# Two-layer conditioned transformer block with full, shifted-window and cross attention

A Trainium2 kernel in raw Bass, and a series of changes to it. Each change is traced through the code, then its result is given.

The kernel runs two layers over two batches of 512 tokens: layer 0 attends over all tokens with queries and keys split into three bf16 parts, and layer 1 attends inside 64-token windows of the shifted sequence. The PE does every matmul and transpose into six PSUM rooms, whose order of use is precomputed in `TURN`; `open_room`, `filled`, `read_room` and `freed` turn that order into counts on the `full` and `free` semaphores. ScalarE computes exponentials and copies rooms out, VectorE does norms, maxima and divisions, and GpSimd builds constants, pads weights and scales the output weights by their gates. The SP queue loads weights and moves the split parts and the row maxima through DMAs, each of which adds 16 to a semaphore.

## The inputs

The reference program's inputs, by name, type and shape:

~~~text
x: float32 [2, 512, 128]
cond_1024: float32 [2, 128]
ctx_1024: float32 [2, 77, 128]
L0_xcond_W_mod: float32 [128, 768]
L0_xcond_b_mod: float32 [768]
L0_xcond_W_qkv: float32 [128, 384]
L0_xcond_b_qkv: float32 [384]
L0_xcond_W_proj: float32 [128, 128]
L0_xcond_b_proj: float32 [128]
L0_xcond_W_qc: float32 [128, 128]
L0_xcond_b_qc: float32 [128]
L0_xcond_W_kvc: float32 [128, 256]
L0_xcond_b_kvc: float32 [256]
L0_xcond_W_cproj: float32 [128, 128]
L0_xcond_b_cproj: float32 [128]
L0_xcond_W_mlp1: float32 [128, 512]
L0_xcond_b_mlp1: float32 [512]
L0_xcond_W_mlp2: float32 [512, 128]
L0_xcond_b_mlp2: float32 [128]
L1_xcond_w_ada: float32 [128, 1152]
L1_xcond_b_ada: float32 [1152]
L1_xcond_w_qkv: float32 [128, 384]
L1_xcond_b_qkv: float32 [384]
L1_xcond_w_so: float32 [128, 128]
L1_xcond_b_so: float32 [128]
L1_xcond_w_q: float32 [128, 128]
L1_xcond_b_q: float32 [128]
L1_xcond_w_kv: float32 [128, 256]
L1_xcond_b_kv: float32 [256]
L1_xcond_w_co: float32 [128, 128]
L1_xcond_b_co: float32 [128]
L1_xcond_w_m1: float32 [128, 1024]
L1_xcond_b_m1: float32 [1024]
L1_xcond_w_m2: float32 [512, 128]
L1_xcond_b_m2: float32 [128]
~~~

## The kernel

This version passes the check below. Parts that the changes do not touch are left out, as marked.

~~~python
from contextlib import ExitStack
import numpy as np
import concourse.bass as bass
from concourse import mybir
ALU = mybir.AluOpType
ACT = mybir.ActivationFunctionType
F32 = mybir.dt.float32
BF16 = mybir.dt.bfloat16
AX_X = mybir.AxisListType.X
B, N, C, S = 2, 512, 128, 77
H, D = 16, 8
P = 128
NT = N // P
SHIFT, WIN = 32, 64
SCALE = float(np.float32(1.0) / np.sqrt(np.float32(D)))
EPS = 1e-6
BIG = 3.0e38
ROWS = 9 * D
G = 4
NG = H // G
HH = 8
HEADS = B * H
UNITS = B * NG * NT
LOOK = G + 3
STEPS = HEADS + LOOK + 2
T_OUT = UNITS // B + LOOK + 2
WINDOWS = "S0 S1 V0 S2 V1 T0 S3 V2 T1 S4 V3 T2 S5 V4 T3 oT S6 V5 T4 out S7 T5 lnT qc".split()
WINDOWS_LATE = {0: ("V6",), 1: ("V7", "T6"), 2: ("T7",)}
NQ, HALF = 4, 256
ARRIVE = ({"oT": -1, "out": 1, "lnT": 3, "qc": 5}, {"oT": 2, "out": 3, "lnT": 4, "qc": 5})
HALVES = B * NT * 2
QUAD = 32
SLOTS, DV = 16, D + 1
MODS = (6, 9)
HID = 512
NC_ = HID // P
VECS = {}
# ... lines 38 to 44 left out
NV = _at
WIDE = ["L0_b_qkv", "L0_b_proj", "L0_b_kvc", "L0_b_cproj", "L0_b_mlp2",
        "L1_b_qkv", "L1_b_so", "L1_b_kv", "L1_b_co", "L1_b_m2"]
WIDE_ROW = [VECS["L0_b_qkv"] + 2, VECS["L0_b_proj"], VECS["L0_b_kvc"] + 1, VECS["L0_b_cproj"], VECS["L0_b_mlp2"],
            VECS["L1_b_qkv"] + 2, VECS["L1_b_so"], VECS["L1_b_kv"] + 1, VECS["L1_b_co"], VECS["L1_b_m2"]]
BV, BVC = (0, 5), (2, 7)
OUTS = [("wproj", 1, 1, (0, 2)), ("wcproj", 1, 3, None), ("wmlp2", NC_, 4, (0, 5)),
        ("wso", 1, 6, (1, 2)), ("wco", 1, 8, (1, 5)), ("wm2", NC_, 9, (1, 8))]
GATES = [(0, 2), (0, 5), (1, 2), (1, 5), (1, 8)]
def rooms_in_turns():
    ring = {"M": ["M0", "M1"], "X": ["X0", "X1"], "W": ["W0", "W1"], "Y": ["X0", "X1", "M1"]}
    count, used, turn = {kind: 0 for kind in ring}, {}, {}
    def use(kind, *key):
        if kind in ring:
            room = ring[kind][count[kind] % len(ring[kind])]
            count[kind] += 1
        else:
            room = kind
        turn[key] = (room, used.get(room, 0))
        used[room] = used.get(room, 0) + 1
# ... lines 65 to 68 left out
    for layer in range(2):
# ... lines 70 to 91 left out
        if layer == 0:
# ... lines 93 to 96 left out
            for t in range(STEPS):
# ... lines 98 to 101 left out
                    if q < 2 and 0 <= t - LOOK < UNITS:
                        use("W", "sT", 0, t - LOOK, q)
                    if q == 1 and t % G == 0 and 1 <= t // G <= B * NG:
                        use("Y", "mT", 0, t // G - 1)
                    if q == 2 and j % NT == 0 and 0 <= j < UNITS:
                        use("M0", "pv", 0, j // NT)
                if t == 1:
                    use("M0", "mods", 1)
                elif t < 4:
                    use("M0", "gates", max(t - 1, 0))
                if j > 0 and j % NT == 0:
                    use("Y", "pvT", 0, j // NT - 1)
                for at, key in ((T_OUT, ("oT", 0, 0)), (T_OUT + 2, ("out", 0, 0)),
                                (T_OUT + 5, ("lnT", 1, 0)), (T_OUT + 7, ("qc", 0, 0))):
                    if t == at:
                        use("Y", *key)
# ... lines 118 to 167 left out
TURN = rooms_in_turns()
def build(nc, ins, out):
    with ExitStack() as ctx:
        def sb(name, shape, dt=F32):
            return ctx.enter_context(nc.sbuf_tensor(name, shape, dt))
        def sem(name):
            return ctx.enter_context(nc.semaphore(name))
        def each(name, n=B):
            return [sem(f"{name}{i}") for i in range(n)]
        bank = {"X0": 0, "X1": 1, "W0": 2, "W1": 4, "M0": 6, "M1": 7}
        psum = ctx.enter_context(nc.psum_tensor("psum", [P, 8 * 512], F32))
        full = {r: sem(f"full_{r}") for r in bank}
        free = {r: sem(f"free_{r}") for r in bank}
        def room(*key):
            r, _ = TURN[key]
            return psum[:, 512 * bank[r]:512 * (bank[r] + (2 if key[0] in ("sT", "sc", "maxw") else 1))]
        def row_groups(ps):
            return ps.rearrange("p (j n) -> p j n", j=2)[:, :, 0:HALF]
        def open_room(pe, *key):
            r, t = TURN[key]
            if t:
                pe.wait_ge(free[r], t)
            return room(*key)
        def filled(ins_, *key):
            ins_.then_inc(full[TURN[key][0]], 1)
        def read_room(eng, *key):
            r, t = TURN[key]
            eng.wait_ge(full[r], t + 1)
            return room(*key)
        def freed(ins_, *key):
            ins_.then_inc(free[TURN[key][0]], 1)
        def wait_full(eng, *key):
            r, t = TURN[key]
            eng.wait_ge(full[r], t + 1)
        def wait_read(eng, *key):
            r, t = TURN[key]
            eng.wait_ge(free[r], t + 1)
        x = sb("x", [P, B, NT, C])
        ctxt = sb("ctxt", [S, B, C])
# ... lines 207 to 210 left out
        W = {}
# ... lines 212 to 229 left out
        gb = sb("gb", [P, len(OUTS), B, C])
        for o, (name, chunks, _, gate) in enumerate(OUTS):
            for b in range(B):
                gw[o, b] = sb(f"gw{o}", [P, chunks * C]) if gate and b else W[name]
        ident = sb("ident", [P, P])
        blank = sb("blank", [P, 2 * DV])
        own_row = sb("own_row", [P, NQ])
        not_max = sb("not_max", [P, 1])
        mask16 = sb("mask16", [P, H])
        krow = sb("krow", [1, 3 * P], BF16)
        negbig = sb("negbig", [P, 1])
        minus_half = sb("minus_half", [P, NT])
        half_tanh = sb("half_tanh", [P, B])
        silu2 = sb("silu2", [P, B])
# ... lines 244 to 267 left out
        QS = [sb(f"QS{b}", [P, H, N], BF16) for b in range(B)]
        KS = [sb(f"KS{b}", [P, H, N], BF16) for b in range(B)]
        QF, KF = [KS[n][:, :, :].rearrange("p h t -> p (h t)").bitcast(F32)
                  .rearrange("p (b c t) -> p b c t", b=B, c=NQ) for n in range(2)]
        V = sb("V", [P, B, NT, H, DV])
        old = QS[1][:, :, :].rearrange("p h t -> p (h t)").bitcast(F32)
        VW = old[:, 0:B * NT * H * 2 * DV].rearrange("p (b i h w e) -> p b i h w e", b=B, i=NT, h=H, w=2)
# ... lines 275 to 297 left out
        scr_q = nc.dram_tensor("scr_q", [B, 3 * D, H * N], BF16, kind="Internal").ap()
        scr_k = nc.dram_tensor("scr_k", [B, 5, D, H * N], BF16, kind="Internal").ap()
# ... lines 300 to 350 left out
        steps = [(b, i) for b in range(B) for i in range(NT)]
        def load_x(eng, b):
            eng.dma_start(x[:, b, 0:NT - 1, :], ins["x"][b, SHIFT:SHIFT + (NT - 1) * P, :]
                          .rearrange("(i p) c -> p i c", p=P)).then_inc(s_x[b], 16)
            eng.dma_start(x[0:P - SHIFT, b, NT - 1, :], ins["x"][b, SHIFT + (NT - 1) * P:N, :]).then_inc(s_x[b], 16)
            eng.dma_start(x[P - SHIFT:P, b, NT - 1, :], ins["x"][b, 0:SHIFT, :]).then_inc(s_x[b], 16)
        def load_w(eng, name, key):
            src = ins[key]
            dst = W[name][:, :]
            if src.shape[0] != P:
                src = src.rearrange("(c p) n -> p c n", p=P)
                dst = dst.rearrange("p (c n) -> p c n", n=C)
            eng.dma_start(dst, src).then_inc(s_w[name], 16)
        def load_vecs(eng, loaded, *names):
            for name in names:
                if name == "cond":
                    src, rows = ins["cond_1024"], B
                else:
                    src = ins[name[:2] + "_xcond" + name[2:]].rearrange("(r c) -> r c", c=C)
                    rows = src.shape[0]
                eng.dma_start(vecs[VECS[name]:VECS[name] + rows, :], src).then_inc(loaded, 16)
        def scratch_out(sp, b):
            sp.wait_ge(s_parts[b], 2)
            sp.dma_start(scr_q[b].rearrange("(j d) (h t) -> (d h) j t", j=3, h=H),
                         qp[:, b, :, :]).then_inc(s_scr[b], 16)
            for first, n in ((0, 3), (3, 2)):
                sp.dma_start(scr_k[b, first:first + n].rearrange("i d (h t) -> (d h) i t", h=H),
                             kp[:, b, 0:n, :]).then_inc(s_scr[b], 16)
        def stack_in(sp, b, g):
            sp.wait_ge(s_scr[b], 48)
            w = G * N
            rows = scr_q[b][:, g * w:(g + 1) * w]
            sp.dma_start(QS[b][0:ROWS, G * g:G * (g + 1), :].rearrange("r h t -> r (h t)"),
                         bass.AP(rows.tensor, rows.offset, [[H * N, 3 * D], [0, 3], [1, w]])
                         ).then_inc(s_stack[b][g], 16)
            rows = scr_k[b].rearrange("p d n -> (p d) n")[0:3 * D, g * w:(g + 1) * w]
            sp.dma_start(KS[b][0:ROWS, G * g:G * (g + 1), :].rearrange("r h t -> r (h t)"),
                         bass.AP(rows.tensor, rows.offset, [[H * N, 3 * D], [D * H * N, 3], [1, w]])
                         ).then_inc(s_stack[b][g], 16)
        def max_rows(sp, b, h0, nh, k, slot, sem_, done):
            sp.wait_ge(s_ms, done)
            n = nh * NT
            for j in range(3):
                sp.dma_start(QS[b][ROWS + j:ROWS + j + 1, h0:h0 + nh, :].rearrange("j h (i t) -> j (h i) t", t=P),
                             mparts[0:n, slot, j, :]).then_inc(sem_, 16)
        def window_max_rows(sp, b):
            wait_read(sp, "mT", 1, b)
            for j in range(NQ):
                sp.dma_start(QF[QUAD * j + D:QUAD * j + DV, b, :, :].rearrange("o c (i t) -> o (c i) t", t=P),
                             mneg[H * j:H * (j + 1), b, :]).then_inc(s_mwrow[b], 16)
        def pv_done(eng, k):
            n, kt = divmod(k, NT)
            if kt == NT - 1:
                wait_full(eng, "pv", 0, n)
            else:
                eng.wait_ge(s_pvd, n * (NT - 1) + kt + 1)
        def constant_rows(sp):
            sp.wait_ge(s_const, 7)
            for b in range(B):
                for r in range(3):
                    sp.dma_start(KS[b][ROWS + r:ROWS + r + 1, :, :].rearrange("r h (i t) -> r (h i) t", t=P),
                                 krow[:, r * P:(r + 1) * P].unsqueeze(1).broadcast_to([1, H * NT, P]))\
                        .then_inc(s_konst, 16)
        @block.sync
        def _(sp):
# ... lines 416 to 420 left out
            for name, key in (("wkv0", "W_kvc"), ("wproj", "W_proj"), ("wqc0", "W_qc"), ("wcproj", "W_cproj"),
                              ("wmlp1", "W_mlp1"), ("wmlp2", "W_mlp2")):
                load_w(sp, name, "L0_xcond_" + key)
            for name, key in (("wkv1", "w_kv"), ("wmod1", "w_ada"), ("wqkv1", "w_qkv")):
                load_w(sp, name, "L1_xcond_" + key)
            constant_rows(sp)
            scratch_out(sp, 0)
            for g in range(NG):
                stack_in(sp, 0, g)
            for n, (b, g) in enumerate(groups):
                max_rows(sp, b, G * g, G, n, n % 2, s_mrow[n % 2], 3 * (n + 1))
                if n == 0:
                    scratch_out(sp, 1)
                if n < NG:
                    stack_in(sp, 1, n)
                if n == NG:
                    for name, key in (("wso", "w_so"), ("wqc1", "w_q"), ("wco", "w_co"), ("wm1", "w_m1"),
                                      ("wm2", "w_m2")):
                        load_w(sp, name, "L1_xcond_" + key)
            for b in range(B):
                window_max_rows(sp, b)
            for b in range(B):
# ... lines 443 to 449 left out
        def _(pool):
            load_vecs(pool, s_vecs1, *(name for name in VECS if name[:2] == "L1"))
            pool.memset(ident[:, :], 0.0).then_inc(s_const, 1)
            pool.memset(mask16[:, :], 1.0).then_inc(s_const, 1)
            pool.wait_ge(s_const, 2)
            pool.affine_select(out=ident[:, :], in_=ident[:, :], compare_op=ALU.not_equal, fill=1.0, base=0,
                               pattern=[[-1, P]], channel_multiplier=1).then_inc(s_ident, 1)
            pool.affine_select(out=mask16[:, :], in_=mask16[:, :], compare_op=ALU.is_ge, fill=0.0, base=0,
                               pattern=[[-D, H]], channel_multiplier=1).then_inc(s_const, 1)
            pool.wait_ge(s_const, 3)
            pool.affine_select(out=mask16[:, :], in_=mask16[:, :], compare_op=ALU.is_ge, fill=0.0, base=D - 1,
                               pattern=[[D, H]], channel_multiplier=-1).then_inc(s_const, 1)
            pool.memset(own_row[:, :], 1.0).then_inc(s_const, 1)
            pool.wait_ge(s_const, 5)
            pool.affine_select(out=own_row[:, :], in_=own_row[:, :], compare_op=ALU.not_equal, fill=0.0, base=-D,
                               pattern=[[-QUAD, NQ]], channel_multiplier=1).then_inc(s_const, 1)
            pool.memset(krow[:, :], 1.0).then_inc(s_const, 1)
            pool.memset(vecsF[:, :, :, D:DV], 1.0).then_inc(s_fz, 1)
            pool.memset(vecsF[:, :, :, DV:QUAD], 0.0).then_inc(s_fz, 1)
            pool.memset(V[:, :, :, :, D:DV], 1.0).then_inc(s_ones, 1)
            pool.memset(vc[:, :, :, :, D:DV], 1.0).then_inc(s_ones, 1)
            def ln_rstd(n, b):
                pool.wait_ge(s_ve[b], n + 1)
                pool.tensor_tensor(rstd[:, b, :], vareps[:, b, :], minus_half[:, 0:NT], ALU.pow).then_inc(s_rstd[b], 1)
            def permute_qk():
                pool.wait_ge(s_w["wqkv0"], 16)
                for n in range(2):
                    pool.tensor_copy(wqk[:, n * C:(n + 1) * C].rearrange("p (d h) -> p d h", h=H),
                                     W["wqkv0"][:, n * C:(n + 1) * C].rearrange("p (h d) -> p d h", d=D))\
                        .then_inc(s_wqk, 1)
            def spread_qk():
                pool.wait_ge(s_w["wqkv1"], 16)
                for n in range(2):
                    pool.memset(wqkF[:, n, :, :, D:QUAD], 0.0).then_inc(s_wqk, 1)
                    pool.tensor_copy(wqkF[:, n, :, :, 0:D], W["wqkv1"][:, n * C:(n + 1) * C]
                                     .rearrange("p (c j d) -> p c j d", c=NQ, j=NQ)).then_inc(s_wqk, 1)
            def window_v_blanks():
                pool.wait_ge(s_blank, 3)
                pool.tensor_copy(VW.rearrange("p b i h w e -> p (b i h) (w e)"),
                                 blank[:, :].unsqueeze(1).broadcast_to([P, B * NT * H, 2 * DV])).then_inc(s_vwz, 1)
            def split_k(b):
                wait_read(pool, "qkv", 0, b, "k")
                pool.tensor_tensor(res[:, b, 1, :], kf[:, b, :], kp[:, b, 0, :], ALU.subtract).then_inc(s_kres[b], 1)
                pool.wait_ge(s_kmid[b], 1)
                pool.tensor_tensor(kp[:, b, 2, :], res[:, b, 1, :], kp[:, b, 1, :], ALU.subtract)\
                    .then_inc(s_parts[b], 1)
            def gate_outputs():
                for n, (name, chunks, row, gate) in enumerate(OUTS):
                    pool.wait_ge(s_w[name], 16)
                    for b in reversed(range(B)):
                        if gate:
                            gk = GATES.index(gate) * B + b
                            wait_read(pool, "gates", gk // 4)
                            if b == 0:
                                pool.wait_ge(s_gw[n], chunks + 1)
                            for c in range(chunks):
                                pool.tensor_tensor(gw[n, b][:, c * C:(c + 1) * C], W[name][:, c * C:(c + 1) * C],
                                                   gates[:, gk, :], ALU.mult).then_inc(s_gw[n], 1)
                            wait_read(pool, "wide", row // 4)
                            pool.tensor_tensor(gb[:, n, b, :], wide[:, row, :], gates[:, gk, :], ALU.mult)\
                                .then_inc(s_gw[n], 1)
                        else:
                            wait_read(pool, "wide", row // 4)
                            pool.tensor_copy(gb[:, n, b, :], wide[:, row, :]).then_inc(s_gw[n], 1)
            def gw_done(n):
                return B * (OUTS[n][1] * (1 if OUTS[n][3] else 0) + 1)
            def add_bias(n, b):
                pool.wait_ge(s_gw[n], gw_done(n))
                pool.wait_ge(s_hat[b], n + 1)
                pool.tensor_tensor(x[:, b, :, :], x[:, b, :, :],
                                   gb[:, n, b, :].unsqueeze(1).broadcast_to([P, NT, C]), ALU.add)\
                    .then_inc(s_xb[b], 1)
            def ctx_blocks(layer):
                pool.wait_ge(s_const, 4)
                wait_read(pool, "kc", layer)
                if layer:
                    wait_read(pool, "out", 1, B - 1)
                for b in range(B):
                    pool.tensor_tensor(kblk[:, b, :, :], kcT[:, layer, b, :].unsqueeze(1).broadcast_to([P, H, S]),
                                       mask16[:, :].unsqueeze(2).broadcast_to([P, H, S]), ALU.mult)\
                        .then_inc(s_kblk, 1)
# ... lines 531 to 543 left out
            for n in (1, 2):
                for b in range(B):
                    ln_rstd(n, b)
                    add_bias(n, b)
                    if n == 1 and b == 0:
                        wait_full(pool, "pv", 0, B * NG - 1)
                        window_v_blanks()
            for b in range(B):
# ... lines 552 to 557 left out
            for e in range(HALVES):
# ... lines 559 to 563 left out
                pool.tensor_tensor(diff[:, k, :].rearrange("p (h s) -> p h s", s=S),
                                   sc[:, k, :].rearrange("p (h s) -> p h s", s=S),
                                   top[:, k, :, 0:1].broadcast_to([P, HH, S]), ALU.subtract).then_inc(s_diff, 1)
                pool.wait_ge(s_ex, HALVES + 2 * (e + 1))
                pool.tensor_tensor(pr[:, k, :], pr[:, k, :], taken[:, k, :], ALU.mult).then_inc(s_pr, 1)
                if e == ARRIVE[1]["out"]:
                    ln_rstd(4, 1)
# ... lines 571 to 578 left out
        def _(act):
            load_vecs(act, s_vecs, "cond", *(name for name in VECS if name[:2] == "L0"))
            wait_read(act, "vecs")
            act.activation(half_tanh[:, :], cols[:, VECS["cond"]:NV], ACT.Tanh, scale=0.5).then_inc(s_ht, 1)
            def ln_out(n, b):
# ... lines 584 to 594 left out
            def k_out(b):
                ps = read_room(act, "qkv", 0, b, "k")
                c = VECS["L0_b_qkv"] + 1
                act.activation(kf[:, b, :], ps, ACT.Identity, bias=cols_dh[:, c:c + 1])
                freed(act.activation(kp[:, b, 0, :], ps, ACT.Identity, bias=cols_dh[:, c:c + 1]), "qkv", 0, b, "k")
            def k_mid(b):
                act.wait_ge(s_kres[b], 1)
                act.activation(kp[:, b, 1, :], res[:, b, 1, :], ACT.Copy).then_inc(s_kmid[b], 1)
            def window_k_out(b):
                r = VECS["L1_b_qkv"] + 1
                for c in range(NQ):
                    ps = read_room(act, "qkv", 1, b, "k", c)
                    freed(act.activation(KF[:, b, c, :], ps, ACT.Identity, bias=colsF[:, c, r:r + 1]),
                          "qkv", 1, b, "k", c)
            def exp_sT(u):
                if u >= 2:
                    pv_done(act, u - 2)
                for half in range(2):
                    ps = read_room(act, "sT", 0, u, half)
                    freed(act.activation(pT[:, u % 2, 1024 * half:1024 * (half + 1)], ps, ACT.Exp),
                          "sT", 0, u, half)
            def exp_window(u):
                if u >= 2:
                    wait_full(act, "pv", 1, u - 2)
                for half in range(2):
                    ps = row_groups(read_room(act, "sT", 1, u, half))
                    freed(act.activation(pT[:, u % 2, N * half:N * (half + 1)].rearrange("p (j n) -> p j n", j=2),
                                         ps, ACT.Exp), "sT", 1, u, half)
            def pv_out(kind, layer, n):
                ps = read_room(act, kind, layer, n)
                if n >= 2:
                    wait_full(act, kind + "T", layer, n - 2)
                wide_ = HALF if (kind, layer) == ("pv", 1) else N
                freed(act.activation(oraw[:, n % 2, 0:wide_], ps[:, 0:wide_], ACT.Copy), kind, layer, n)
            def oT_out(m, b):
                ps = read_room(act, "oT", m, b)
                ins_ = act.activation(oT[:, b, :], ps, ACT.Copy)
                freed(ins_, "oT", m, b)
# ... lines 633 to 753 left out
        def _(dve):
            state = {"rden": 0, "ms": 0}
            def ln_stats(n, b):
# ... lines 757 to 768 left out
                dve.wait_ge(s_mv[b], n + 1)
                dve.tensor_scalar(vareps[:, b, :], mv[:, b, :, 1], EPS, None, ALU.add).then_inc(s_ve[b], 1)
            def ln_norm(n, b):
                dve.wait_ge(s_rstd[b], n + 1)
                for i in range(NT):
                    last = dve.tensor_scalar(xhat[:, b, i, :], x[:, b, i, :], mv[:, b, i, 0:1], rstd[:, b, i:i + 1],
                                             ALU.subtract, ALU.mult)
                last.then_inc(s_hat[b], 1)
# ... lines 777 to 784 left out
                dve.wait_ge(s_qsplit[b], 1)
                dve.tensor_copy(qp[:, b, 1, :], res[:, b, 0, :]).then_inc(s_qsplit[b], 1)
                dve.wait_ge(s_qsplit[b], 2)
                dve.tensor_tensor(qp[:, b, 2, :], res[:, b, 0, :], qp[:, b, 1, :], ALU.subtract)\
                    .then_inc(s_parts[b], 1)
            def window_q_out(b):
                if b == 0:
                    dve.wait_ge(s_blank, 5)
                r = VECS["L1_b_qkv"]
                for c in range(NQ):
                    ps = read_room(dve, "qkv", 1, b, "q", c)
                    freed(dve.tensor_scalar(QF[:, b, c, :], ps, colsF[:, c, r:r + 1], SCALE, ALU.add, ALU.mult),
                          "qkv", 1, b, "q", c)
            def window_v_out(b):
# ... lines 799 to 808 left out
            def v_out(b):
# ... lines 810 to 818 left out
                freed(ins_, "qkv", layer, b, "v")
            def split_max(n, rows, key):
                k = state["ms"]
                slot = n % 2
                ps = read_room(dve, *key)[0:rows, 0:P]
                if n >= 2:
                    dve.wait_ge(s_mrow[slot], 48 * (n // 2))
                dve.tensor_scalar(mparts[0:rows, slot, 0, :], ps, -1.0, None, ALU.mult).then_inc(s_ms, 1)
                dve.wait_ge(s_ms, k + 1)
                ins_ = dve.scalar_tensor_tensor(out=mres[0:rows, :], in0=ps, scalar=-1.0,
                                                in1=mparts[0:rows, slot, 0, :], op0=ALU.mult, op1=ALU.subtract)
                freed(ins_, *key)
                wait_read(dve, *key)
                dve.tensor_copy(mparts[0:rows, slot, 1, :], mres[0:rows, :]).then_inc(s_ms, 1)
                dve.wait_ge(s_ms, k + 2)
                dve.tensor_tensor(mparts[0:rows, slot, 2, :], mres[0:rows, :], mparts[0:rows, slot, 1, :],
                                  ALU.subtract).then_inc(s_ms, 1)
                state["ms"] = k + 3
            def divide(key, dst, ni, nh):
                ps = read_room(dve, *key).rearrange("p (i h e) -> p i h e", i=ni, e=QUAD)
                k = state["rden"]
# ... lines 840 to 845 left out
            def o_view(b, i0, ni, h0, nh):
                return o[:, b, i0:i0 + ni, D * h0:D * (h0 + nh)].rearrange("p i (h d) -> p i h d", d=D)
            def residual(n, b):
                ps = read_room(dve, "out", n, b)
                dve.wait_ge(s_xb[b], n + 1)
                ins_ = dve.tensor_tensor(x[:, b, :, :], ps.rearrange("p (i c) -> p i c", c=C), x[:, b, :, :], ALU.add)
                freed(ins_, "out", n, b)
            def mod_out(layer):
                ps = read_room(dve, "mods", layer)
                c = VECS["L0_b_mod" if layer == 0 else "L1_b_ada"]
                k = MODS[layer]
                freed(dve.tensor_tensor(mod[layer][:, :, :], ps[:, 0:B * k].rearrange("p (k b) -> p k b", b=B),
                                        cols[:, c:c + k].unsqueeze(2).broadcast_to([P, k, B]), ALU.add),
                      "mods", layer)
                wait_read(dve, "mods", layer)
                scales = mod[layer][:, :, :].rearrange("p (k t) b -> p k t b", t=3)[:, :, 1, :]
                dve.tensor_scalar(scales, scales, 1.0, None, ALU.add).then_inc(s_mod, 1)
            dve.memset(negbig[:, :], -BIG).then_inc(s_nb, 1)
            dve.memset(minus_half[:, :], -0.5).then_inc(s_mh, 1)
            dve.memset(blank[:, :], 0.0).then_inc(s_blank, 1)
            for b in range(B):
                ln_stats(0, b)
            dve.wait_ge(s_blank, 1)
            for w in range(2):
                dve.memset(blank[w * WIN:(w + 1) * WIN, DV * w + D:DV * (w + 1)], 1.0).then_inc(s_blank, 1)
            dve.wait_ge(s_ctx, 16)
            for c in range(B):
# ... lines 873 to 876 left out
            dve.wait_ge(s_cst, 2 * B)
            dve.tensor_scalar(cve[:, :], cmv[:, :, 1], EPS, None, ALU.add).then_inc(s_cst, 1)
            dve.wait_ge(s_vecs, 16 * sum(name[:2] != "L1" for name in VECS))
            dve.wait_ge(s_vecs1, 16 * sum(name[:2] == "L1" for name in VECS))
            dve.tensor_copy(vecs_dh[:, :].rearrange("r (d h) -> r d h", h=H),
                            vecs[:, :].rearrange("r (h d) -> r d h", d=D)).then_inc(s_dh, 1)
            dve.tensor_copy(vecsF[:, :, :, 0:D],
                            vecs[:, :].rearrange("r (c j d) -> r c j d", c=NQ, j=NQ)).then_inc(s_dh, 1)
            for b in range(B):
                ln_norm(0, b)
            ps = read_room(dve, "vecs")
            dve.tensor_copy(cols[:, :], ps[:, 0:NV])
            dve.tensor_copy(cols_dh[:, :], ps[:, 64:64 + NV])
            freed(dve.tensor_copy(colsF[:, :, :], ps[:, 128:128 + 64 * NQ].rearrange("p (c r) -> p c r", c=NQ)[:, :, 0:NV]),
                  "vecs")
            dve.wait_ge(s_const, 6)
            dve.tensor_reduce(not_max[:, :], own_row[:, :], AX_X, ALU.min).then_inc(s_blank, 1)
            dve.wait_ge(s_blank, 4)
            wait_read(dve, "vecs")
            r = VECS["L1_b_qkv"]
            dve.tensor_scalar(colsF[:, :, r], colsF[:, :, r], not_max[:, 0:1], None, ALU.mult).then_inc(s_blank, 1)
            dve.wait_ge(s_ht, 1)
            dve.scalar_tensor_tensor(out=silu2[:, :], in0=half_tanh[:, :], scalar=1.0, in1=cols[:, VECS["cond"]:NV],
                                     op0=ALU.add, op1=ALU.mult).then_inc(s_sil, 1)
            dve.wait_ge(s_sil, 1)
            dve.tensor_scalar(silu_c[:, :], silu2[:, :], 0.5, None, ALU.mult).then_inc(s_sil, 1)
            mod_out(0)
            def qc_out(layer, b):
                c = VECS["L0_b_qc" if layer == 0 else "L1_b_q"]
                ps = read_room(dve, "qc", layer, b)
                freed(dve.tensor_scalar(qf[:, b, :], ps, cols[:, c:c + 1], SCALE, ALU.add, ALU.mult), "qc", layer, b)
# ... lines 908 to 925 left out
            def gate_mul(b, c):
                v = VECS["L1_b_m1"] + NC_ + c
                ps = read_room(dve, "mlpb", b, c)
                wait_read(dve, "mlp", 1, b, c)
                freed(dve.scalar_tensor_tensor(out=gT[:, b, c, :], in0=ps[:, 0:N], scalar=cols[:, v:v + 1],
                                               in1=sa[b][c % 2], op0=ALU.add, op1=ALU.mult), "mlpb", b, c)
            for layer in range(2):
# ... lines 933 to 943 left out
                else:
# ... lines 945 to 947 left out
                    for c in range(B):
                        dve.tensor_scalar(chat[:, c, :], ctxt[:, c, :], cmv[:, c, 0:1], crstd[:, c:c + 1],
                                          ALU.subtract, ALU.mult).then_inc(s_chat, 1)
                if layer == 0:
                    for b in range(B):
# ... lines 953 to 960 left out
                if layer == 0:
                    for t in range(STEPS):
# ... lines 963 to 966 left out
                            if t < HEADS:
                                ps = read_room(dve, "max", t, q)
                                freed(dve.tensor_reduce(mx[:, n % 3, NT * hh + q:NT * hh + q + 1], ps, AX_X, ALU.max),
                                      "max", t, q)
                            if q == 1 and hh == 0 and 1 <= n <= B * NG:
                                split_max(n - 1, G * NT, ("mT", 0, n - 1))
                        if t == 1:
                            mod_out(1)
                        j = t - LOOK - 1
                        if j > 0 and j % NT == 0:
                            b, g = groups[j // NT - 1]
                            divide(("pvT", 0, j // NT - 1), o_view(b, 0, NT, G * g, G), NT, G)
                        if t == T_OUT + 2:
# ... lines 980 to 994 left out
                for e in range(HALVES + 4):
# ... lines 996 to 1009 left out
                    if layer == 1 and e < HALVES:
# ... lines 1011 to 1016 left out
                        for h in range(HH):
                            dve.max(top[:, k, h, 0:8], row(sc, h)).then_inc(s_top, 1)
                        for h in range(HH):
                            dve.wait_ge(s_top, base + h + 1)
                            dve.match_replace(out=row(left, h), in_to_replace=top[:, k, h, 0:8],
                                              in_values=row(sc, h), imm_value=-BIG).then_inc(s_top, 1)
                        for h in range(HH):
                            dve.wait_ge(s_top, base + HH + h + 1)
                            dve.max(top[:, k, h, 8:16], row(left, h)).then_inc(s_top, 1)
                        for h in range(HH):
                            dve.wait_ge(s_top, base + 2 * HH + h + 1)
                            ins_ = dve.match_replace(out=row(left, h), in_to_replace=top[:, k, h, 8:16],
                                                     in_values=row(left, h), imm_value=-BIG)
# ... lines 1030 to 1063 left out
        def _(pe):
            def ln_T(n, b):
                ps = open_room(pe, "lnT", n, b)
                pe.wait_ge(s_hat[b], n + 1)
                for i in range(NT):
                    last = pe.transpose(ps[:, i * P:(i + 1) * P], xhat[:, b, i, :], ident[:, :])
                filled(last, "lnT", n, b)
# ... lines 1071 to 1088 left out
            def v(layer, b):
                w = W[f"wqkv{layer}"]
                ps = open_room(pe, "qkv", layer, b, "v")
                for i in range(NT):
                    last = pe.matmul(ps[:, i * C:(i + 1) * C], hT[:, b, i * P:(i + 1) * P], w[:, 2 * C:3 * C],
                                     start=True, stop=True)
                filled(last, "qkv", layer, b, "v")
# ... lines 1096 to 1107 left out
            def project(n, m, b):
# ... lines 1109 to 1111 left out
                if not OUTS[n][3]:
                    pe.wait_ge(s_w[OUTS[n][0]], 16)
                for i in range(NT):
                    last = pe.matmul(ps[:, i * C:(i + 1) * C], oT[:, b, i * P:(i + 1) * P], gw[n, b][:, :],
# ... lines 1116 to 1137 left out
            def wide_rows(n):
                ps = open_room(pe, "wide", n)
                for k in range(4 * n, min(4 * n + 4, len(WIDE))):
                    r = WIDE_ROW[k]
                    last = pe.matmul(ps[:, (k % 4) * C:(k % 4 + 1) * C],
                                     ident[0:NV, r:r + 1].broadcast_to([NV, P]), vecs[:, :],
                                     start=True, stop=True)
                filled(last, "wide", n)
            def mod_columns(layer):
                ps = open_room(pe, "mods", layer)
                pe.wait_ge(s_w[f"wmod{layer}"], 16)
                for k in range(MODS[layer]):
                    last = pe.matmul(ps[:, B * k:B * (k + 1)], W[f"wmod{layer}"][:, k * C:(k + 1) * C],
                                     silu_c[:, :], start=True, stop=True)
                filled(last, "mods", layer)
            def gate_rows(n):
                ps = open_room(pe, "gates", n)
                for k in range(4 * n, min(4 * n + 4, len(GATES) * B)):
                    (gl, gi), b = GATES[k // B], k % B
                    pe.wait_ge(s_mod, gl + 1)
                    last = pe.matmul(ps[:, (k % 4) * C:(k % 4 + 1) * C],
                                     mod[gl][:, gi, b:b + 1].broadcast_to([P, P]), ident[:, :], start=True, stop=True)
                filled(last, "gates", n)
            for n in range(2):
                wide_rows(n)
            pe.wait_ge(s_sil, 2)
            mod_columns(0)
            def max_L0(j, q):
                b, h = divmod(j, H)
                if q == 0 and h % G == 0:
                    pe.wait_ge(s_stack[b][h // G], 32)
                ps = open_room(pe, "max", j, q)
                filled(pe.matmul(ps, QS[b][0:ROWS, h, q * P:(q + 1) * P], KS[b][0:ROWS, h, :],
                                 start=True, stop=True), "max", j, q)
# ... lines 1172 to 1183 left out
            def pv_L0(j):
                n, kt = divmod(j, NT)
                b, g = groups[n]
                ps = open_room(pe, "pv", 0, n) if kt == 0 else room("pv", 0, n)
                if g == 0 and kt == 0:
                    wait_read(pe, "qkv", 0, b, "v")
                for half in range(2):
                    wait_read(pe, "sT", 0, j, half)
                for hh in range(G):
                    last = pe.matmul(ps[QUAD * hh:QUAD * hh + DV, :], V[:, b, kt, G * g + hh, :],
                                     pT[:, j % 2, hh * N:(hh + 1) * N], start=(kt == 0), stop=(kt == NT - 1))
                if kt == NT - 1:
                    filled(last, "pv", 0, n)
                else:
                    last.then_inc(s_pvd, 1)
            def pv_turn(kind, layer, n):
                ps = open_room(pe, kind + "T", layer, n)
                wait_read(pe, kind, layer, n)
                for i in range(NT):
                    if (kind, layer) == ("pv", 1):
                        last = pe.transpose(ps[0:WIN, i * P:(i + 1) * P], oraw[:, n % 2, i * WIN:(i + 1) * WIN], ident[:, :])
                    else:
                        last = pe.transpose(ps[:, i * P:(i + 1) * P], oraw[:, n % 2, i * P:(i + 1) * P], ident[:, :])
                filled(last, kind + "T", layer, n)
            def mx_turn(key, src, rows, *last_max):
                ps = open_room(pe, *key)
                wait_read(pe, *last_max)
                filled(pe.transpose(ps[0:rows, 0:P], src, ident[:, :]), *key)
# ... lines 1212 to 1243 left out
            def window_maxima(b):
# ... lines 1245 to 1247 left out
                for i in range(NT):
                    for half in range(2):
                        ps = row_groups(open_room(pe, "maxw", b, i, half))
                        for c in range(NQ):
                            for j in range(2):
                                for w in range(2):
                                    t0, q0 = i * P + w * WIN, QUAD * (2 * half + j)
                                    last = pe.matmul(ps[w * WIN:(w + 1) * WIN, j, c * WIN:(c + 1) * WIN],
                                                     QF[q0:q0 + QUAD, b, c, t0:t0 + WIN],
                                                     KF[q0:q0 + QUAD, b, c, t0:t0 + WIN],
                                                     start=True, stop=True)
                        filled(last, "maxw", b, i, half)
                mx_turn(("mT", 1, b), mxw[:, b, :, :, :].rearrange("p j c i -> p (j c i)"), H * NT,
                        "maxw", b, NT - 1, 1)
            def window(item):
                if item == "oT":
# ... lines 1264 to 1272 left out
                if stage == "S":
                    if i == 0:
                        pe.wait_ge(s_mwrow[b], 16 * NQ)
                    for half in range(2):
                        ps = row_groups(open_room(pe, "sT", 1, u, half))
                        for c in range(NQ):
                            for j in range(2):
                                for w in range(2):
                                    t0, q0 = i * P + w * WIN, QUAD * (2 * half + j)
                                    last = pe.matmul(ps[w * WIN:(w + 1) * WIN, j, c * WIN:(c + 1) * WIN],
                                                     KF[q0:q0 + QUAD, b, c, t0:t0 + WIN],
                                                     QF[q0:q0 + QUAD, b, c, t0:t0 + WIN],
                                                     start=True, stop=True)
                        filled(last, "sT", 1, u, half)
                elif stage == "V":
                    ps = open_room(pe, "pv", 1, u)
                    if i == 0:
                        wait_read(pe, "qkv", 1, b, "v")
# ... lines 1291 to 1301 left out
            def qc(layer, b):
                ps = open_room(pe, "qc", layer, b)
                pe.wait_ge(s_w[f"wqc{layer}"], 16)
                wait_read(pe, "lnT", 3 * layer + 1, b)
                filled(pe.matmul(ps, W[f"wqc{layer}"][:, :], hT[:, b, :], start=True, stop=True), "qc", layer, b)
            def mlp_in(layer, b, c):
                name = "wmlp1" if layer == 0 else "wm1"
                w = W[name]
                pe.wait_ge(s_w[name], 16)
                wait_read(pe, "lnT", 3 * layer + 2, b)
                ps = open_room(pe, "mlp", layer, b, c)
# ... lines 1313 to 1318 left out
            for layer in range(2):
# ... lines 1320 to 1331 left out
                if layer == 0:
# ... lines 1333 to 1342 left out
                    for l2 in range(2):
                        w = W[f"wkv{l2}"]
                        ps = open_room(pe, "kc", l2)
                        pe.wait_ge(s_w[f"wkv{l2}"], 16)
                        filled(pe.matmul(ps[:, 0:B * S], w[:, 0:C], ctxT[:, l2, :], start=True, stop=True), "kc", l2)
                        ps = open_room(pe, "vc", l2)
# ... lines 1349 to 1352 left out
                    for t in range(STEPS):
# ... lines 1354 to 1358 left out
                                sT_L0(t - LOOK, q)
                            if q == 1 and t % G == 0 and 1 <= t // G <= B * NG:
                                n = t // G - 1
                                mx_turn(("mT", 0, n), mx[:, n % 3, :], G * NT, "max", t - 1, NT - 1)
                            if q == 2 and 0 <= j < UNITS:
                                pv_L0(j)
                        if t == 1:
                            mod_columns(1)
                        elif t < 4:
                            gate_rows(max(t - 1, 0))
                        if j > 0 and j % NT == 0:
                            pv_turn("pv", 0, j // NT - 1)
                        if t == T_OUT:
                            o_turn(0, 0, "pvT", 0, NG - 1)
                        if t == T_OUT + 2:
                            project(0, 0, 0)
# ... lines 1375 to 1419 left out
_INS = ["x", "cond_1024", "ctx_1024",
# ... lines 1421 to 1426 left out
def kernel(**inputs):
# ... lines 1428 to 1433 left out
    for name in _INS:
        a = _np.ascontiguousarray(inputs[name])
        arrays[f"in_{name}_dram"] = a
        args[name] = nc.dram_tensor(f"in_{name}_dram", a.shape, _mybir.dt.from_np(a.dtype), kind="ExternalInput").ap()
    out = nc.dram_tensor("out_0_dram", (B, N, C), _mybir.dt.float32, kind="ExternalOutput").ap()
# ... lines 1439 to 1442 left out
~~~

## The check

Each version is built for the chip and then run in the instruction-level simulator with its race detector on. The run must end, and the outputs must be finite and agree with the reference within bounds. A version can fail by a data race (a PSUM bank conflict among them), a semaphore race, a deadlock, NaN or inf, wrong values, a read of memory that it has not written, or a refusal by the build. The simulator fills memory that was never written with NaN and refuses most reads of bytes that still belong to an earlier tile.

## Change 1, to the kernel above

~~~diff
--- before.py
+++ after.py
@@ -405,7 +405,7 @@
             else:
                 eng.wait_ge(s_pvd, n * (NT - 1) + kt + 1)
         def constant_rows(sp):
-            sp.wait_ge(s_const, 7)
+            sp.wait_ge(s_const, 5)
             for b in range(B):
                 for r in range(3):
                     sp.dma_start(KS[b][ROWS + r:ROWS + r + 1, :, :].rearrange("r h (i t) -> r (h i) t", t=P),
~~~

The change lowers the value of `s_const` that `constant_rows` waits for from 7 to 5 before its DMAs copy `krow` into `KS`. Two things are to be checked: whether the `memset` of `krow` is complete by the time `s_const` reaches 5, and whether any earlier wait or DMA on the `sp` queue orders that `memset` before the reads of `krow`.

On the Pool queue `s_const` is counted in this order: the `memset` of `ident` (1) and of `mask16` (2), the two `affine_select` calls on `mask16` (3 and 4), the `memset` of `own_row` (5), the `affine_select` on `own_row` (6), and `pool.memset(krow[:, :], 1.0)` (7). The line `pool.wait_ge(s_const, 5)` stands in front of the last two. When the value 5 appears, the `krow` write has therefore not even started. A count of 5 covers `own_row` and nothing of `krow`.

On the `sp` queue, the printed `load_w` calls before `constant_rows` contain no wait and only raise `s_w[name]`. The Trainium skill's page on DMA states that a DMA's semaphore wait happens on the issuing sequencer before dispatch, so the only order between the two sides is the value of `s_const`.

The first `sp.dma_start` of `constant_rows` reads `krow[:, 0:128]` into row `ROWS` of `KS[0]`. Nothing places the Pool `memset` before that read, so the DMA's read of `krow` races with the write.

Verdict: it fails with a data race.

Result: the version failed with a data race.

~~~text
RaceCondition: Single-core race (core 0)
READ(krow) without proper synchronization with prior op WRITE(krow) which is Pool instruction #21, but this READ is only synchronized with Pool instructions through #19. The current op is SDMA packets on HWDGE queue of SP (qSPDynamicHW) engines 0,1,2,3,4,5,6,7,8,9,10,11,12,13,14,15 (#18 on engine 0).
Prior Instruction I-187 :  PL Memset out=[dt.bfloat16@krow_set:[[384, 1], [1, 384]]] mode=Const constant=16256  update:S[consts_set]++1
Current Instruction I-71 :  SP DMACopy wait:S[consts_set]>=5 out=[dt.bfloat16@KS0_set+589824:[[8192, 1], [128, 64], [1, 128]]] in=[dt.bfloat16@krow_set:[[384, 1], [0, 64], [1, 128]]] queue=qSPDynamicHW mode=Copy oob_is_err=True cce_op=AluOpType.bypass single_packet=False ant_dge_precooked=False  update:S[stack_consts_loaded]+=16
~~~

## Change 2, to the kernel above

~~~diff
--- before.py
+++ after.py
@@ -233,8 +233,6 @@
                 gw[o, b] = sb(f"gw{o}", [P, chunks * C]) if gate and b else W[name]
         ident = sb("ident", [P, P])
         blank = sb("blank", [P, 2 * DV])
-        own_row = sb("own_row", [P, NQ])
-        not_max = sb("not_max", [P, 1])
         mask16 = sb("mask16", [P, H])
         krow = sb("krow", [1, 3 * P], BF16)
         negbig = sb("negbig", [P, 1])
@@ -405,7 +403,7 @@
             else:
                 eng.wait_ge(s_pvd, n * (NT - 1) + kt + 1)
         def constant_rows(sp):
-            sp.wait_ge(s_const, 7)
+            sp.wait_ge(s_const, 5)
             for b in range(B):
                 for r in range(3):
                     sp.dma_start(KS[b][ROWS + r:ROWS + r + 1, :, :].rearrange("r h (i t) -> r (h i) t", t=P),
@@ -459,10 +457,6 @@
             pool.wait_ge(s_const, 3)
             pool.affine_select(out=mask16[:, :], in_=mask16[:, :], compare_op=ALU.is_ge, fill=0.0, base=D - 1,
                                pattern=[[D, H]], channel_multiplier=-1).then_inc(s_const, 1)
-            pool.memset(own_row[:, :], 1.0).then_inc(s_const, 1)
-            pool.wait_ge(s_const, 5)
-            pool.affine_select(out=own_row[:, :], in_=own_row[:, :], compare_op=ALU.not_equal, fill=0.0, base=-D,
-                               pattern=[[-QUAD, NQ]], channel_multiplier=1).then_inc(s_const, 1)
             pool.memset(krow[:, :], 1.0).then_inc(s_const, 1)
             pool.memset(vecsF[:, :, :, D:DV], 1.0).then_inc(s_fz, 1)
             pool.memset(vecsF[:, :, :, DV:QUAD], 0.0).then_inc(s_fz, 1)
@@ -788,8 +782,6 @@
                 dve.tensor_tensor(qp[:, b, 2, :], res[:, b, 0, :], qp[:, b, 1, :], ALU.subtract)\
                     .then_inc(s_parts[b], 1)
             def window_q_out(b):
-                if b == 0:
-                    dve.wait_ge(s_blank, 5)
                 r = VECS["L1_b_qkv"]
                 for c in range(NQ):
                     ps = read_room(dve, "qkv", 1, b, "q", c)
@@ -889,12 +881,6 @@
             dve.tensor_copy(cols_dh[:, :], ps[:, 64:64 + NV])
             freed(dve.tensor_copy(colsF[:, :, :], ps[:, 128:128 + 64 * NQ].rearrange("p (c r) -> p c r", c=NQ)[:, :, 0:NV]),
                   "vecs")
-            dve.wait_ge(s_const, 6)
-            dve.tensor_reduce(not_max[:, :], own_row[:, :], AX_X, ALU.min).then_inc(s_blank, 1)
-            dve.wait_ge(s_blank, 4)
-            wait_read(dve, "vecs")
-            r = VECS["L1_b_qkv"]
-            dve.tensor_scalar(colsF[:, :, r], colsF[:, :, r], not_max[:, 0:1], None, ALU.mult).then_inc(s_blank, 1)
             dve.wait_ge(s_ht, 1)
             dve.scalar_tensor_tensor(out=silu2[:, :], in0=half_tanh[:, :], scalar=1.0, in1=cols[:, VECS["cond"]:NV],
                                      op0=ALU.add, op1=ALU.mult).then_inc(s_sil, 1)
@@ -1154,9 +1140,13 @@
                 ps = open_room(pe, "gates", n)
                 for k in range(4 * n, min(4 * n + 4, len(GATES) * B)):
                     (gl, gi), b = GATES[k // B], k % B
-                    pe.wait_ge(s_mod, gl + 1)
-                    last = pe.matmul(ps[:, (k % 4) * C:(k % 4 + 1) * C],
-                                     mod[gl][:, gi, b:b + 1].broadcast_to([P, P]), ident[:, :], start=True, stop=True)
+                    pe.wait_ge(s_w[f"wmod{gl}"], 16)
+                    r = VECS["L0_b_mod" if gl == 0 else "L1_b_ada"] + gi
+                    dst = ps[:, (k % 4) * C:(k % 4 + 1) * C]
+                    pe.matmul(dst, silu_c[:, b:b + 1].broadcast_to([P, P]),
+                              W[f"wmod{gl}"][:, gi * C:(gi + 1) * C], start=True, stop=False)
+                    last = pe.matmul(dst, ident[0:NV, r:r + 1].broadcast_to([NV, P]), vecs[:, :],
+                                     start=False, stop=True)
                 filled(last, "gates", n)
             for n in range(2):
                 wide_rows(n)
@@ -1253,8 +1243,7 @@
                                 for w in range(2):
                                     t0, q0 = i * P + w * WIN, QUAD * (2 * half + j)
                                     last = pe.matmul(ps[w * WIN:(w + 1) * WIN, j, c * WIN:(c + 1) * WIN],
-                                                     QF[q0:q0 + QUAD, b, c, t0:t0 + WIN],
-                                                     KF[q0:q0 + QUAD, b, c, t0:t0 + WIN],
+                                                     QF[q0:q0 + D, b, c, t0:t0 + WIN], KF[q0:q0 + D, b, c, t0:t0 + WIN],
                                                      start=True, stop=True)
                         filled(last, "maxw", b, i, half)
                 mx_turn(("mT", 1, b), mxw[:, b, :, :, :].rearrange("p j c i -> p (j c i)"), H * NT,
@@ -1280,8 +1269,7 @@
                                 for w in range(2):
                                     t0, q0 = i * P + w * WIN, QUAD * (2 * half + j)
                                     last = pe.matmul(ps[w * WIN:(w + 1) * WIN, j, c * WIN:(c + 1) * WIN],
-                                                     KF[q0:q0 + QUAD, b, c, t0:t0 + WIN],
-                                                     QF[q0:q0 + QUAD, b, c, t0:t0 + WIN],
+                                                     KF[q0:q0 + DV, b, c, t0:t0 + WIN], QF[q0:q0 + DV, b, c, t0:t0 + WIN],
                                                      start=True, stop=True)
                         filled(last, "sT", 1, u, half)
                 elif stage == "V":
~~~

The change drops `own_row` and `not_max`, cuts the window matmuls to `D` or `DV` rows, and builds `gates` from `silu_c`, `wmod` and `vecs`. Two things are to be checked: whether the `D` and `DV` rows of `QF` and `KF` hold every term the maxima and scores need, and whether each column group in `gate_rows` sums exactly its own two matmuls.

`spread_qk` zeroes columns `D:QUAD` of `wqkF`, so rows 8 to 31 of each 32-row group receive only the bias in `colsF`, which comes from `vecsF`: 1.0 at `D:DV`, 0.0 at `DV:QUAD`. Rows 0 to 7 hold the whole query or key, which is all the maxima need; row 8 of `QF`, now `SCALE`, lies outside the `D` slice. For the scores `window_max_rows` puts `mneg` into that row, stage "S" waits for `16 * NQ`, and row 8 of `KF` is 1. Rows 9 to 31 were zero products.

For each `k` the first matmul gives `silu_c` times the gate's weights on every partition, and the second adds row `r` of `vecs`. `start=True` clears written-bits across the bank, as the skill's PSUM page says, but each pair is adjacent and column ranges are disjoint. `start=False` therefore adds to its own product only.

Without the two `own_row` increments, `krow` is the fifth on `s_const`, matching `constant_rows`. `s_blank` ends at 3, which `window_v_blanks` awaits. The removed `wait_read(dve, "vecs")` is covered by the wait on `s_ht`, which ScalarE raises after its own `wait_read(act, "vecs")`.

Verdict: it passes the check.

Result: the version passed the check.

## Change 3, on top of change 2

~~~diff
--- before.py
+++ after.py
@@ -1140,13 +1140,9 @@
                 ps = open_room(pe, "gates", n)
                 for k in range(4 * n, min(4 * n + 4, len(GATES) * B)):
                     (gl, gi), b = GATES[k // B], k % B
-                    pe.wait_ge(s_w[f"wmod{gl}"], 16)
-                    r = VECS["L0_b_mod" if gl == 0 else "L1_b_ada"] + gi
-                    dst = ps[:, (k % 4) * C:(k % 4 + 1) * C]
-                    pe.matmul(dst, silu_c[:, b:b + 1].broadcast_to([P, P]),
-                              W[f"wmod{gl}"][:, gi * C:(gi + 1) * C], start=True, stop=False)
-                    last = pe.matmul(dst, ident[0:NV, r:r + 1].broadcast_to([NV, P]), vecs[:, :],
-                                     start=False, stop=True)
+                    pe.wait_ge(s_mod, gl + 1)
+                    last = pe.matmul(ps[:, (k % 4) * C:(k % 4 + 1) * C],
+                                     mod[gl][:, gi, b:b + 1].broadcast_to([P, P]), ident[:, :], start=True, stop=True)
                 filled(last, "gates", n)
             for n in range(2):
                 wide_rows(n)
~~~

The change makes `gate_rows` wait on `s_mod` again and spread columns of `mod[gl]` with one matmul against `ident`, replacing the two accumulating matmuls. Two things are to be checked: whether `s_mod` can reach `gl + 1` without needing a later turn of room `M0`, and whether `mod[gl][:, gi, b:b + 1]` holds the finished gate column when it is read.

`gate_rows(0)` covers `k` 0 to 3, both gates of layer 0, and asks for `s_mod` 1; `mod_out(0)` stands before the DVE's step loop. `gate_rows(1)` and `gate_rows(2)` serve layer 1 and ask for 2. `rooms_in_turns` gives `M0` to `gates` 0, `mods` 1, `gates` 1 and `gates` 2 at steps 0 to 3, and the PE issues them in that order. `mod_out(1)` runs at DVE step 1. It waits for `full` of `mods` 1, filled at PE step 1, then frees that turn and raises `s_mod` to 2. Both waits are met by `mods` turns that the PE has issued before them, `mod_columns(0)` ahead of the step loop and `mod_columns(1)` at step 1.

`mod_out` first writes all of `mod[layer]` as product plus bias, waits for its own `freed`, and then adds 1.0 to entries 1 and 4, and in layer 1 also to 7. Only this last instruction increments `s_mod`, so the tile is finished at `gl + 1`. The gates are entries 2, 5 and 8, which the addition leaves alone. As stationary operand the broadcast column against `ident` gives `mod[n, gi, b]` at column `n` of every partition, in 128 columns private to each `k`.

Verdict: it passes the check.

Result: the version passed the check.

## Change 4, to the kernel above

~~~diff
--- before.py
+++ after.py
@@ -1253,8 +1253,7 @@
                                 for w in range(2):
                                     t0, q0 = i * P + w * WIN, QUAD * (2 * half + j)
                                     last = pe.matmul(ps[w * WIN:(w + 1) * WIN, j, c * WIN:(c + 1) * WIN],
-                                                     QF[q0:q0 + QUAD, b, c, t0:t0 + WIN],
-                                                     KF[q0:q0 + QUAD, b, c, t0:t0 + WIN],
+                                                     QF[q0:q0 + D, b, c, t0:t0 + WIN], KF[q0:q0 + D, b, c, t0:t0 + WIN],
                                                      start=True, stop=True)
                         filled(last, "maxw", b, i, half)
                 mx_turn(("mT", 1, b), mxw[:, b, :, :, :].rearrange("p j c i -> p (j c i)"), H * NT,
~~~

The change makes the matmuls in `window_maxima` contract over the first `D` rows of each row group of `QF` and `KF` instead of all `QUAD` rows. Two things are to be checked: whether the omitted rows contribute nothing to the maxima, and whether the `S` stage, which still reads `QUAD` rows, finds every one of them written and in step with those maxima.

`spread_qk` writes 0.0 into columns `D:QUAD` of `wqkF`, so rows 8 to 31 of each group of `QF` and `KF` hold bias alone. `vecsF` carries 1.0 at `D:DV` and 0.0 at `DV:QUAD`. For the query, `colsF[:, :, r]` is multiplied by `not_max`, the minimum of `own_row`, which is 0 at partitions 8, 40, 72 and 104; `window_q_out` waits for `s_blank` 5 before using it. Row 8 of `QF` is thus 0 while row 8 of `KF` is 1, and rows 9 to 31 are 0 in both. The omitted 24 products are all zero, and the maxima over rows 0 to 7 are unchanged.

`window_q_out` and `window_k_out` write all 128 partitions of each `c`, so no row that stage "S" reads is unwritten. Row 8 of `QF` is then replaced by `mneg` through `NQ` = 4 DMAs, issued after `wait_read(sp, "mT", 1, b)`, and "S" waits for 16 * 4 = 64 on `s_mwrow[b]`. Its 32-row product is the same dot product plus `mneg` times 1, so each score is shifted by the maximum of that very dot product.

Verdict: it passes the check.

Result: the version passed the check.
